# A change to a kernel

A Trainium2 kernel in raw Bass. Each change is traced through the code before it is run; then its result is given, and at the end why.

## The inputs

From the reference program:

~~~python
kernel_name = 'mk_conv_attn_hybrid_d2_conv_nchw512_r4_95f944'
~~~

The reference program's inputs, by name, type and shape:

~~~text
x: float32 [16, 128, 16, 16]
L0_conv_K_w: float32 [49, 128]
L0_conv_K_b: float32 [49]
L0_conv_conv0_w: float32 [128, 128]
L0_conv_conv0_b: float32 [128]
L0_conv_ln_w: float32 [128, 7, 7]
L0_conv_ln_b: float32 [128, 7, 7]
L0_conv_conv1_w: float32 [128, 128]
L0_conv_conv1_b: float32 [128]
L1_ffn_router_w: float32 [128, 8]
L1_ffn_router_b: float32 [8]
L1_ffn_w1: float32 [8, 128, 256]
L1_ffn_b1: float32 [8, 256]
L1_ffn_wg: float32 [8, 256, 256]
L1_ffn_bg: float32 [8, 256]
L1_ffn_wv: float32 [8, 256, 256]
L1_ffn_bv: float32 [8, 256]
L1_ffn_w2: float32 [8, 256, 128]
L1_ffn_b2: float32 [8, 128]
~~~

## The kernel

This version passes the check below. Parts that the changes do not touch are left out, as marked.

~~~python
from contextlib import ExitStack
import numpy as np
import concourse.bass as bass
from concourse import mybir
F32 = mybir.dt.float32
BF16 = mybir.dt.bfloat16
F32R = mybir.dt.float32r
U32 = mybir.dt.uint32
I32 = mybir.dt.int32
ALU = mybir.AluOpType
ACT = mybir.ActivationFunctionType
AX = mybir.AxisListType
P = 128
BATCH, C, SIDE_IN, TAPS = 16, 128, 16, 7
HW = SIDE_IN * SIDE_IN
# ... lines 16 to 18 left out
PAIRS = BATCH // 2
CHUNKS = HW // P
TILES = 2 * CHUNKS
PAIR_TOKENS = 2 * HW
TOKENS = BATCH * HW
EXPERTS, HID = 8, 256
# ... lines 25 to 33 left out
ROWS = EXPERTS * REGION + P
ROW = C + 4
SPLIT = 6
HALVES = ((0, SPLIT), (SPLIT, PAIRS))
# ... lines 38 to 41 left out
def constants():
    k = np.arange(P)
    ident = np.eye(P)
    group = (k[:, None] // GROUP == k[None, :] // GROUP) / GROUP
    mean = np.full((P, P), 1.0 / (C * KK))
    before = (k[:, None] < k[None, :]).astype(np.float64)
# ... lines 48 to 50 left out
    pos = np.arange(HW)
# ... lines 52 to 65 left out
    inv = np.zeros((P, 4, HW))
    inv[:WIDE, 0], inv[:WIDE, 1] = re[:, :WIDE].T, im[:, :WIDE].T
    inv[:BOTH, 2], inv[:BOTH, 3] = both(re, -re).T, both(im, im).T
    return {"ident": ident, "group": group, "mean": mean, "before": before,
            "fwd": fwd, "tapf": tapf, "inv": inv.reshape(P, -1)}
WIDTHS = {"ident": P, "group": P, "mean": P, "before": P, "fwd": CHUNKS * (2 * WIDE + BOTH),
          "tapf": 2 * WIDE + 2 * BOTH, "inv": 4 * HW}
STARTS = dict(zip(WIDTHS, np.cumsum([0] + list(WIDTHS.values())).tolist()))
CONST_COLS = sum(WIDTHS.values())
# ... lines 75 to 79 left out
def build(nc, a_in, out):
# ... lines 81 to 85 left out
    with ctx:
        rows_dram = [nc.dram_tensor(f"rows_dram{k}", (ROWS, ROW), F32, kind="Internal").ap() for k in range(2)]
        moe_dram = [nc.dram_tensor(f"moe_dram{k}", (2 * TOKENS, C), F32, kind="Internal").ap() for k in range(2)]
        const = sb("const", [P, CONST_COLS])
        def cst(name):
            return const[:, STARTS[name]:STARTS[name] + WIDTHS[name]]
        ident, group_avg, mean_all = cst("ident"), cst("group"), cst("mean")
# ... lines 93 to 98 left out
        before = sb("before", [P, P], BF16)
# ... lines 100 to 120 left out
        xt = sb("xt", [P, PAIRS, TILES, C])
# ... lines 122 to 134 left out
        kexp = sb("kexp", [P, HW])
        ktot = sb("ktot", [P, 1])
        krec = sb("krec", [P, 1])
        kprob = sb("kprob", [P, HW])
# ... lines 139 to 161 left out
        e_attn = sb("e_attn", [P, 2, CHUNKS, HW])
        asum = sb("asum", [P, 2, CHUNKS])
        arec = sb("arec", [P, 2, CHUNKS])
        t2 = sb("t2", [P, PAIRS, TILES, C])
# ... lines 166 to 172 left out
        iota8 = sb("iota8", [P, EXPERTS])
        dest = sb("dest", [P, PAIRS, TILES, 2], U32)
# ... lines 175 to 183 left out
        base = sb("base", [P, PAIRS + 2, EXPERTS])
# ... lines 185 to 188 left out
        banks = [ctx.enter_context(nc.psum_tensor(f"bank{i}", [P, 512], F32)) for i in range(8)]
        bank_k, bank_t, bank_b, bank_o, bank_s0, bank_s1, bank_d0, bank_d1 = banks
        bank_s = (bank_s0, bank_s1)
        bank_d = (bank_d0, bank_d1)
# ... lines 193 to 198 left out
        ld_c1b, ld_router = sem("ld_c1b"), sem("ld_router")
        ld_w2, ld_b2 = sem("ld_w2"), sem("ld_b2")
        ld_bg = [sem("ld_bg0"), sem("ld_bg1")]
        router_sub, router_done = sem("router_sub"), sem("router_done")
        bgt_psum, bgt_done = sem("bgt_psum"), sem("bgt_done")
        const_ready = sem("const_ready")
        iota_ready = sem("iota_ready")
        gn_step = sem("gn_step")
        gn_mv_done, gn_avg, gn_e2_done = sem("gn_mv_done"), sem("gn_avg"), sem("gn_e2_done")
        gn_avg2, gn_var_done, gn_rstd_done, g_done = sem("gn_avg2"), sem("gn_var_done"), sem("gn_rstd_done"), sem("g_done")
        wmul_psum, whigh_done, wlow_done = sem("wmul_psum"), sem("whigh_done"), sem("wlow_done")
        wdiff_done, wbias_done = sem("wdiff_done"), sem("wbias_done")
        keys_done, gt_psum, gt_done = sem("keys_done"), sem("gt_psum"), sem("gt_done")
        key_step = sem("key_step")
        kshift_done, kexp_done, krec_done, kprob_done = sem("kshift_done"), sem("kexp_done"), sem("krec_done"), sem("kprob_done")
        pt_psum, pt_done, fraw_psum, fraw_done = sem("pt_psum"), sem("pt_done"), sem("fraw_psum"), sem("fraw_done")
        conv0_psum, f0_done, fmean_psum, fcen_done = sem("conv0_psum"), sem("f0_done"), sem("fmean_psum"), sem("fcen_done")
        fsqs_done, fvar_psum, fvar_done, frstd_done = sem("fsqs_done"), sem("fvar_psum"), sem("fvar_done"), sem("frstd_done")
        flw_done, fln_done, frelu_done = sem("flw_done"), sem("fln_done"), sem("frelu_done")
        filt_psum, filt_done = sem("filt_psum"), sem("filt_done")
        ghat_psum, ghat_done = sem("ghat_psum"), sem("ghat_done")
        what_psum, zhat_done = sem("what_psum"), sem("zhat_done")
        prod_done = sem("prod_done")
        conv_psum, t1_done = sem("conv_psum"), sem("t1_done")
        ln_step = sem("ln_step")
        ln_var_done, ln_rstd_done = sem("ln_var_done"), sem("ln_rstd_done")
        z_done, zt_psum, qt_done = sem("z_done"), sem("zt_psum"), sem("qt_done")
        score_psum, e_done = sem("score_psum"), sem("e_done")
        arec_done, attn_psum, t2_done = sem("arec_done"), sem("attn_psum"), sem("t2_done")
        ln2_step = sem("ln2_step")
        ln2_var_done, ln2_rstd_done = sem("ln2_var_done"), sem("ln2_rstd_done")
        z2_done, row2_done, z2t_psum, z2t_done = sem("z2_done"), sem("row2_done"), sem("z2t_psum"), sem("z2t_done")
        logit_psum, logits_done = sem("logit_psum"), sem("logits_done")
        route_step = sem("route_step")
        lshift_done, lexp_done, either_done = sem("lshift_done"), sem("lexp_done"), sem("either_done")
        rank_psum, base_done, pos_done, row_done = sem("rank_psum"), sem("base_done"), sem("pos_done"), sem("row_done")
        sent = [sem("sent0"), sem("sent1")]
        STAGES = 7
        rounds = PAIRS + STAGES - 3
        LAST = PAIRS - 1
# ... lines 239 to 245 stand in the diff
        def stages(i):
            return [p if 0 <= p < PAIRS else None for p in range(i, i - STAGES, -1)]
        def through(i, stage):
            return min(max(i - stage + 1, 0), PAIRS)
        N, A, B, D, E = 0, 1, 2, 4, 5
        CC = 3
        expert_rounds = list(range(1, EXPERTS + 1))
        def experts_through(i):
            return sum(r <= i for r in expert_rounds)
        def expert_in(i):
            return experts_through(i) - 1 if i in expert_rounds else None
        def after(eng, semaphore, count):
            if count > 0:
                eng.wait_ge(semaphore, count)
        with nc.Block() as block:
            @block.sync
            def _(sp):
                def load_x(p):
                    sp.dma_start(xc[:, p % 2, :].rearrange("c (b n) -> c b n", b=2),
                                 a_in["x"][2 * p:2 * p + 2].rearrange("b c n -> c b n")).then_inc(ld_x[p % 2], 16)
                def load_w(e):
                    sp.dma_start(wgv[:, e % 2, :, 0:HID],
                                 a_in["wg"][e].rearrange("(h p) f -> p h f", p=P)).then_inc(ld_w[e % 2], 16)
                    sp.dma_start(wgv[:, e % 2, :, HID:2 * HID],
                                 a_in["wv"][e].rearrange("(h p) f -> p h f", p=P)).then_inc(ld_w[e % 2], 16)
                    sp.dma_start(w1t[:, e % 2, :, :],
                                 a_in["w1t"][e].rearrange("(h p) d -> p h d", p=P)).then_inc(ld_w[e % 2], 16)
                load_x(0)
                sp.dma_start(const[:, 0:STARTS["fwd"]], a_in["const"][:, 0:STARTS["fwd"]]).then_inc(ld_c1, 16)
                sp.dma_start(small[:, :], a_in["small"]).then_inc(ld_c1, 16)
                load_x(1)
                load_w(0)
                sp.dma_start(const[:, STARTS["fwd"]:CONST_COLS], a_in["const"][:, STARTS["fwd"]:CONST_COLS]).then_inc(ld_c2, 16)
                load_w(1)
                def load_bg(e):
                    sp.dma_start(bg_row[0:1, e % 2, :].rearrange("o (r f) -> o r f", f=P),
                                 bgt[4 * e:4 * e + 4, :]).then_inc(ld_bg[e % 2], 16)
                sp.wait_ge(bgt_done, 1)
                load_bg(0)
                load_bg(1)
# ... lines 286 to 290 left out
                for p in range(2, PAIRS):
                    sp.wait_ge(g_done, p - 1)
# ... lines 293 to 295 left out
                    if p < 2 + PAIRS // 2:
# ... lines 297 to 302 left out
            def _(pool):
# ... lines 304 to 306 left out
                pool.iota(iota8[:, :], pattern=[[1, EXPERTS]], base=0, channel_multiplier=0,
                          allow_small_or_imprecise_dtypes=True).then_inc(iota_ready, 1)
                for k in (0, SPLIT + 1):
                    pool.iota(base[:, k, :], pattern=[[REGION, EXPERTS]], base=0, channel_multiplier=0,
                              allow_small_or_imprecise_dtypes=True).then_inc(iota_ready, 1)
                pool.iota(dest[:, :, :, :], pattern=[[TILES, PAIRS], [1, TILES], [TOKENS, 2]],
                          base=0, channel_multiplier=PAIRS * TILES).then_inc(iota_ready, 1)
                pool.wait_ge(iota_ready, 5)
                experts["constants"](pool)
                def dispatch(f, tiles):
                    for t in tiles:
                        for k in range(2):
                            pool.indirect_dma_start(
                                rows_dram[f >= SPLIT], bass.IndirectOffsetOnAxis(ap=slot[:, f % 2, 2 * t + k:2 * t + k + 1], axis=0),
                                row[:, f % 2, t, k, :], None).then_inc(sent[f % 2], 16)
                for i in range(rounds):
# ... lines 323 to 330 left out
                    if n is not None:
                        pool.wait_ge(gn_var_done, n + 1)
                        after(pool, g_done, n - 1)
                        pool.tensor_tensor(gn_rstd[:, n % 2, :], gn_var[:, :], minus_half[:, 0:2], ALU.pow).then_inc(gn_rstd_done, 1)
                    if c is not None:
                        pool.wait_ge(ln_var_done, c + 1)
                        after(pool, z_done, c)
# ... lines 338 to 342 left out
                    if d is not None:
                        pool.wait_ge(ln2_var_done, d + 1)
                        after(pool, z2_done, d)
                        pool.tensor_tensor(ln2_rstd[:, :], ln2_var[:, :], minus_half[:, :], ALU.pow).then_inc(ln2_rstd_done, 1)
                dispatch(LAST - 1, range(1, TILES))
                def last_dispatch(t):
                    pool.wait_ge(row_done, PAIRS)
                    pool.wait_ge(row2_done, PAIRS)
                    dispatch(LAST, range(t, t + 1))
                experts["gpsimd"](pool, last_dispatch)
            @block.scalar
            def _(act):
# ... lines 355 to 360 left out
                def router_input(e):
                    act.wait_ge(z2t_psum, e + 1)
                    after(act, logit_psum, e)
                    act.activation(z2t[:, :], bank_t[:, :], ACT.Copy).then_inc(z2t_done, 1)
# ... lines 365 to 371 left out
                for i in range(rounds):
                    n, a, b, c, d, e, _ = stages(i)
                    x = expert_in(i)
                    if a is not None:
# ... lines 376 to 378 left out
                        act.activation(gt[:, a % 2, :, :].rearrange("p h c -> p (h c)"), bank_t[:, :], ACT.Copy).then_inc(gt_done, 1)
# ... lines 380 to 382 left out
                    if b is not None:
# ... lines 384 to 386 left out
                        for s in range(2):
                            last = act.activation(f0[:, s, :], bank_b[:, s * KK:(s + 1) * KK], ACT.Identity, bias=c0_b,
# ... lines 389 to 397 left out
                    if d is not None:
                        act.wait_ge(zt_psum, d + 1)
                        after(act, score_psum, 2 * d)
                        act.activation(qt[:, :], bank_t[:, :], ACT.Tanh).then_inc(qt_done, 1)
# ... lines 402 to 407 left out
                    if a is not None:
                        act.wait_ge(kshift_done, a + 1)
                        after(act, kprob_done, a)
                        act.activation(kexp[:, :], bank_k[:, 0:HW], ACT.Exp, bias=kshift[:, 0:1], accum_out=ktot[:, 0:1]).then_inc(kexp_done, 1)
# ... lines 412 to 414 left out
                    if d is not None:
                        after(act, attn_psum, d)
                        after(act, arec_done, d)
                        for s in range(2):
                            act.wait_ge(score_psum, 2 * d + s + 1)
                            for h in range(CHUNKS):
                                act.activation(e_attn[:, s, h, :], bank_s[s][:, h * HW:(h + 1) * HW], ACT.Exp,
# ... lines 422 to 427 left out
                    if a is not None:
                        act.wait_ge(pt_psum, a + 1)
                        after(act, fraw_psum, a)
                        act.activation(pt[:, :, :].rearrange("p h k -> p (h k)"), bank_k[:, HW:2 * HW], ACT.Copy).then_inc(pt_done, 1)
# ... lines 432 to 434 left out
                    if a is not None:
                        act.wait_ge(fraw_psum, a + 1)
                        after(act, conv0_psum, a - 1)
                        act.activation(fraw[:, a % 2, :, :], bank_k[:, 0:2 * KKP].rearrange("p (s k) -> p s k", s=2)[:, :, 0:KK],
# ... lines 439 to 442 left out
                experts["scalar"](act, lambda: router_input(LAST), lambda: second_row(LAST), lambda: weights_exp(LAST))
            @block.vector
            def _(dve):
# ... lines 446 to 485 left out
                def rest_products(c):
                    dve.wait_ge(ghat_done, 2 * c + 2)
                    dve.wait_ge(what_psum, 2 * c + 2)
                    dve.tensor_tensor(zhat[0:BOTH, 2:4, :], bank_d1[0:BOTH, :].rearrange("p (r c) -> p r c", r=2),
                                      spread(ghat[0:BOTH, c % 2, 2, :], 1, 2), ALU.mult).then_inc(zhat_done, 1)
                def rows_of(e):
# ... lines 492 to 497 left out
                    last.then_inc(z2_done, 1)
                def logits_of(e):
                    source = bank_t if e == LAST else bank_b
# ... lines 501 to 514 left out
                def chosen_of(e):
                    dve.wait_ge(route_step, 7 * e + 2)
                    for t in range(TILES):
                        last = dve.tensor_tensor(chosen[:, t, :, :], spread(iota8[:, :], 1, 2),
# ... lines 519 to 532 left out
                def positions_of(e):
                    source = bank_t if e == LAST else bank_b
                    dve.wait_ge(rank_psum, e + 1)
                    after(dve, base_done, e)
                    dve.tensor_tensor(base[:, base_at(e) + 1, :], base[:, base_at(e), :], source[:, 96:96 + EXPERTS], ALU.add).then_inc(base_done, 1)
                    dve.tensor_tensor(pos[:, :, :], source[:, 64:96].rearrange("p (t e) -> p t e", t=TILES),
                                      spread(base[:, base_at(e), :], 1, TILES), ALU.add).then_inc(pos_done, 1)
# ... lines 540 to 550 left out
                def last_pair(j):
                    if j == 2:
                        rows_of(LAST)
                    if j == 10:
                        logits_of(LAST)
                    if j == 11:
                        best_of(LAST)
                    if j == 12:
                        best_index_of(LAST)
                    if j == 13:
                        chosen_of(LAST)
                    if j == 14:
                        either_of(LAST)
                    if j == 16:
                        exp_sum_of(LAST)
                    if j == 17:
                        exp_reciprocal_of(LAST)
                    if j == 18:
                        weights_of(LAST)
                    if j == 19:
                        positions_of(LAST)
                    if j == 20:
                        chosen_positions_of(LAST)
                    if j == 21:
                        slots_of(LAST)
                    if j == 22:
                        slot_indices_of(LAST)
# ... lines 578 to 585 left out
                for i in range(rounds):
                    n, a, b, c, d, e, _ = stages(i)
# ... lines 588 to 590 left out
                        dve.tensor_copy(before[:, :], cst("before")).then_inc(const_ready, 1)
# ... lines 592 to 596 left out
                    if b is not None:
                        dve.wait_ge(fmean_psum, b + 1)
                        after(dve, fsqs_done, b)
                        dve.tensor_tensor(fcen[:, :, :], f0[:, :, :], spread(bank_b[:, 128:130], 2, KK), ALU.subtract).then_inc(fcen_done, 1)
                    if a is not None:
                        dve.wait_ge(keys_done, a + 1)
                        dve.reduce_max(kmax[:, :], bank_k[:, 0:HW], AX.X).then_inc(key_step, 1)
# ... lines 604 to 625 left out
                    if n is not None:
                        dve.wait_ge(ld_x[n % 2], 16 * (n // 2 + 1))
                        for s in range(2):
                            last = dve.bn_stats(gn_raw[:, n % 2, s, :], xc[:, n % 2, s * HW:(s + 1) * HW])
# ... lines 630 to 648 left out
                    if b is not None:
                        dve.wait_ge(fvar_psum, b + 1)
                        dve.tensor_scalar(fvar[:, :], bank_b[:, 132:134], EPS, None, ALU.add).then_inc(fvar_done, 1)
                    if e is not None:
                        either_of(e)
                        exp_sum_of(e)
                        if e == LAST - 1:
# ... lines 656 to 660 left out
                    if n is not None:
                        dve.wait_ge(gn_avg, n + 1)
                        dve.tensor_tensor(gn_dev[:, :], gn_mv[:, n % 2, :, 0], bank_d1[:, 0:2], ALU.subtract).then_inc(gn_step, 1)
                        dve.tensor_copy(gn_mean[:, n % 2, :], bank_d1[:, 0:2])
# ... lines 665 to 682 left out
                    if c is not None:
# ... lines 684 to 686 left out
                        dve.tensor_tensor(t1[:, c % 2, :, :].rearrange("p t c -> p (t c)"), bank_o[:, :],
# ... lines 688 to 690 left out
                    if n is not None:
                        dve.wait_ge(gn_avg2, n + 1)
                        dve.tensor_scalar(gn_var[:, :], bank_d1[:, 4:6], EPS, None, ALU.add).then_inc(gn_var_done, 1)
# ... lines 694 to 698 left out
                    if n is not None:
# ... lines 700 to 702 left out
                        for s in range(2):
                            last = dve.tensor_scalar(gbuf[:, n % 2, s * HW:(s + 1) * HW], xc[:, n % 2, s * HW:(s + 1) * HW],
                                                     gn_mean[:, n % 2, s:s + 1], gn_rstd[:, n % 2, s:s + 1],
                                                     ALU.subtract, ALU.mult)
                        last.then_inc(g_done, 1)
                    if d is not None:
                        dve.wait_ge(e_done, 4 * (d + 1))
                        dve.reciprocal(arec[:, :, :], asum[:, :, :]).then_inc(arec_done, 1)
                    if e is not None:
                        slots_of(e)
                    if b is not None:
                        if b == 0:
                            dve.wait_ge(ld_c1b, 16)
                        dve.wait_ge(filt_psum, b + 1)
                        after(dve, what_psum, 2 * b)
                        dve.tensor_tensor(filt[:, :, :], bank_b[0:KK, 256:512].rearrange("k (s c) -> k s c", s=2),
                                          spread(c1_b[:, :], 1, 2), ALU.add).then_inc(filt_done, 1)
                    if e is not None:
                        slot_indices_of(e)
                    if c is not None:
                        dve.wait_ge(ln_rstd_done, c + 1)
                        after(dve, attn_psum, c - 1)
                        for t in range(TILES):
                            last = dve.tensor_scalar(z[:, c % 2, t, :], t1[:, c % 2, t, :], ln_mv[:, t, 0:1], ln_rstd[:, t:t + 1],
                                                     ALU.subtract, ALU.mult)
                        last.then_inc(z_done, 1)
                    if d is not None:
                        dve.wait_ge(arec_done, d + 1)
                        dve.wait_ge(attn_psum, d + 1)
                        for t in range(TILES):
                            h, s = divmod(t, 2)
                            last = dve.scalar_tensor_tensor(t2[:, d, t, :], bank_o[:, t * C:(t + 1) * C], arec[:, s, h:h + 1],
                                                            t1[:, d % 2, t, :], ALU.mult, ALU.add)
                        last.then_inc(t2_done, 1)
                        dve.wait_ge(t2_done, d + 1)
                        layer_norm_stats(t2[:, d], ln2_raw, ln2_mv, ln2_var, ln2_step, ln2_var_done, d)
                    if e == SPLIT - 1:
                        experts["tables"](dve, 0)
                    if x is not None and a is None:
                        weight_bias(x)
                        low_part(x)
                    if i == 0:
                        dve.wait_ge(bgt_psum, 1)
                        dve.tensor_copy(bgt[:, :], bank_b[0:EXPERTS * 4, 0:P]).then_inc(bgt_done, 1)
                    if expert_in(i + 1) is not None:
                        weight_differences(expert_in(i + 1))
                experts["vector"](dve, last_pair)
# ... lines 750 to 755 stand in the diff
                            last = pe.matmul(bank_s[r // 2][0:tile_rows[r], r % 2 * 2 * C:(r % 2 + 1) * 2 * C],
                                             fwd[:, h, tile_cols[r]], gt[:, b % 2, h, :],
# ... lines 758 to 766 stand in the diff
                def router(i, e):
# ... lines 768 to 777 stand in the diff
                def ranks(i, e):
                    bank = bank_t if e == LAST else bank_b
                    if e == 0:
                        pe.wait_ge(const_ready, 1)
                    pe.wait_ge(either_done, e + 1)
                    after(pe, fvar_done, through(i, B))
                    for t in range(TILES):
                        for u in range(t):
                            pe.matmul(bank[:, 64 + t * EXPERTS:64 + (t + 1) * EXPERTS], ones[:, :], either[:, u, :], start=(u == 0), stop=False)
                        pe.matmul(bank[:, 64 + t * EXPERTS:64 + (t + 1) * EXPERTS], before[:, :], either[:, t, :], start=(t == 0), stop=True)
                    for u in range(TILES):
                        last = pe.matmul(bank[:, 96:96 + EXPERTS], ones[:, :], either[:, u, :], start=(u == 0), stop=(u == TILES - 1))
                    last.then_inc(rank_psum, 1)
                def attention(i, d):
                    pe.wait_ge(e_done, 4 * (d + 1))
                    after(pe, t1_done, through(i, CC))
                    after(pe, t2_done, d)
                    for h in range(CHUNKS):
                        for s in range(2):
                            for k in range(CHUNKS):
                                last = pe.matmul(bank_o[:, (h * 2 + s) * C:(h * 2 + s + 1) * C], e_attn[:, s, k, h * P:(h + 1) * P],
# ... lines 799 to 808 stand in the diff
                    last.then_inc(zt_psum, 1)
                def expert_weights(i, x):
                    pe.wait_ge(wdiff_done, x + 1)
                    after(pe, prod_done, through(i, CC))
                    after(pe, wlow_done, x)
                    for h in range(2):
                        last = pe.matmul(bank_d0[:, :], w1d[:, h, :], wgv[:, x % 2, h, :], start=(h == 0), stop=(h == 1))
                    last.then_inc(wmul_psum, 1)
                for i in range(rounds):
# ... lines 818 to 827 stand in the diff
                                                    gbuf[:, a % 2, s * HW + h * P:s * HW + (h + 1) * P], ident)
                        last.then_inc(gt_psum, 1)
                        after(pe, fraw_done, a)
                        for s in range(2):
                            last = pe.matmul(bank_k[s * KKP:(s + 1) * KKP, 0:HW], kw_t, gbuf[:, a % 2, s * HW:(s + 1) * HW], start=True, stop=True)
                        last.then_inc(keys_done, 1)
                    if x is not None and b is None and a is not None:
                        expert_weights(i, x)
                    if b is not None:
                        pe.wait_ge(fraw_done, b + 1)
                        after(pe, filt_done, b)
                        after(pe, pos_done, through(i - 1, E))
                        pe.matmul(bank_b[:, 0:2 * KK], c0_t, fraw[:, b % 2, :, :].rearrange("p s k -> p (s k)"), start=True, stop=True).then_inc(conv0_psum, 1)
                    if c is not None:
                        pe.wait_ge(filt_done, c + 1)
                        if c == 0:
                            pe.wait_ge(ld_c2, 16)
                        after(pe, prod_done, c)
                        after(pe, zhat_done, 2 * c)
                        after(pe, wlow_done, experts_through(i - 1))
                        for r in range(4):
                            last = pe.matmul(bank_d[r // 2][0:tile_rows[r], r % 2 * 2 * C:(r % 2 + 1) * 2 * C],
                                             tapf[0:KK, tile_cols[r]], filt[:, :, :].rearrange("k s c -> k (s c)"),
                                             start=True, stop=True)
# ... lines 852 to 857 stand in the diff
                        if b == 0:
                            pe.wait_ge(ld_c2, 16)
                        after(pe, ghat_done, 2 * b)
                        after(pe, e_done, 4 * through(i - 1, D))
                        features_spectrum(b, (0, 1))
                    if b is not None:
                        features_spectrum(b, (2,))
                    if d is not None:
                        features_of_z(i, d)
# ... lines 867 to 875 stand in the diff
                                                 qt[:, s * HW:(s + 1) * HW], start=True, stop=True)
                            last.then_inc(score_psum, 1)
                    if e is not None and b is None:
                        router_input(i, e)
                        router(i, e)
# ... lines 881 to 892 stand in the diff
                        last.then_inc(pt_psum, 1)
                    if n is not None:
                        pe.wait_ge(gn_mv_done, n + 1)
                        after(pe, zhat_done, 2 * through(i, CC))
                        pe.matmul(bank_d1[:, 0:2], group_avg, gn_mv[:, n % 2, :, 0], start=True, stop=True).then_inc(gn_avg, 1)
                    if c is not None:
                        pe.wait_ge(zhat_done, 2 * (c + 1))
                        after(pe, t2_done, through(i - 1, D))
                        after(pe, t1_done, c)
                        for h in range(CHUNKS):
                            for r in range(4):
                                last = pe.matmul(bank_o[:, h * 2 * C:(h + 1) * 2 * C], inv[0:tile_rows[r], r, h * P:(h + 1) * P],
                                                 zhat[0:tile_rows[r], r, :], start=(r == 0), stop=(r == 3))
                        last.then_inc(conv_psum, 1)
                    if d is not None and c is None:
                        attention(i, d)
                    if i == rounds - 1:
                        experts["table_columns"](pe, 0)
# ... lines 911 to 916 stand in the diff
                        pe.wait_ge(pt_done, a + 1)
                        pe.wait_ge(gt_done, a + 1)
                        for s in range(2):
                            for h in range(CHUNKS):
                                last = pe.matmul(bank_k[:, s * KKP:(s + 1) * KKP], gt[:, a % 2, h, s * C:(s + 1) * C],
                                                 pt[:, h, s * KKP:(s + 1) * KKP], start=(h == 0), stop=(h == CHUNKS - 1))
                        last.then_inc(fraw_psum, 1)
                    if d is not None and c is not None:
                        attention(i, d)
                    if b is not None:
                        pe.wait_ge(frelu_done, b + 1)
                        after(pe, pos_done, through(i, E))
                        for s in range(2):
                            last = pe.matmul(bank_b[0:KK, 256 + s * C:256 + (s + 1) * C], frelu[:, s, :], c1_t, start=True, stop=True)
                        last.then_inc(filt_psum, 1)
                    if x is not None and a is None:
                        expert_weights(i, x)
                    if i == 0:
                        pe.wait_ge(ld_bias, 32)
                        pe.transpose(bank_b[0:EXPERTS * 4, 0:P], bgv[:, :], ident).then_inc(bgt_psum, 1)
                    if i == 1:
                        pe.wait_ge(bgt_done, 1)
                def last_pair(j):
                    if j == 5:
                        router_input(rounds, LAST)
                    if j == 8:
                        router(rounds, LAST)
                    if j == 17:
                        ranks(rounds, LAST)
                    if j == 28:
                        experts["table_columns"](pe, 1)
# ... lines 948 to 953 stand in the diff
    A = COUNTS[0]
    NTHR = SPLIT * PAIR_TOKENS // P
    ZERO = EXPERTS * REGION
    region = sb("region", [P, E])
    threshold = sb("threshold", [P, NTHR])
    channel = sb("channel", [P, 1])
    channel_rows = sb("channel_rows", [P, 1])
    iota9 = sb("iota9", [P, E + 1])
    count = sb("count", [P, E])
    more = sb("more", [P, E, NTHR])
    nblk = sb("nblk", [P, E])
    upto = sb("upto", [P, E, E])
    cumt = sb("cumt", [P, E, E])
    cum = sb("cum", [P, E])
    cum_before = sb("cum_before", [P, E])
    offset = sb("offset", [P, E + 1])
    past = sb("past", [P, E])
    expert = sb("expert", [P, 1])
    offs = sb("offs", [P, E + 1])
    start = sb("start", [P, 1])
    block_row = sb("block_row", [P, 1])
    block_expert = sb("block_expert", [P, 1])
    table = sb("table", [1, 2, 2, P], I32)
    pad_at = sb("pad_at", [1, 2, E], I32)
    pad_row = sb("pad_row", [P, ROW])
    warm = sb("warm", [P, 1])
    xs = sb("xs", [P, U, ROW])
    x_high = sb("x_high", [P, 2, P], F32R)
    x_low = sb("x_low", [P, 2, P], F32R)
    silu = sb("silu", [P, 2, HID])
    gated = sb("gated", [P, 2, HID])
    gatedt = sb("gatedt", [P, 2, HID])
    ys = sb("ys", [P, U, C])
    in_wgv = g["wgv"].rearrange("p a b f -> p (a b f)").rearrange("p (b t c) -> p b t c", t=TILES, c=C)
    in_z, in_exp = g["z"], g["e_attn"].rearrange("p s h n -> p s (h n)").rearrange("p s (t c) -> p s t c", c=C)
    y_second = [in_wgv[:, 0], in_wgv[:, 1], in_wgv[:, 2], in_wgv[:, 3], in_z[:, 0], in_z[:, 1], in_exp[:, 0], in_exp[:, 1]]
    bank_k, bank_t, bank_b, bank_o, bank_s0, bank_s1, bank_d0, bank_d1 = banks
    bank_x, bank_h, bank_g, bank_y = (bank_k, bank_d0), (bank_s0, bank_s1), bank_o, (bank_b, bank_d1)
    names = ("consts triangle pads_sent zeros_sent pad_at_ready chain "
             "block_ready table_psum table_ready "
             "xt_psum xhigh_done xlow_done h_psum silu_done gated_done gt_psum gt_done y_psum ys_done "
             "sum1_done sum_done stored").split()
    S = {n: sem("moe_" + n) for n in names}
    xs_loaded = [sem(f"moe_xs_loaded{u}") for u in range(U)]
    ys_sent = [sem(f"moe_ys_sent{u}") for u in range(U)]
    y_loaded = [sem(f"moe_y_loaded{p}") for p in range(PAIRS)]
# ... lines 1000 to 1003 left out
    def constants_(pool):
        pool.memset(pad_row[:, :], 0.0)
        pool.iota(region[:, :], pattern=[[REGION, E]], base=0, channel_multiplier=0, allow_small_or_imprecise_dtypes=True)
        pool.iota(threshold[:, :], pattern=[[P, NTHR]], base=0, channel_multiplier=0, allow_small_or_imprecise_dtypes=True)
        pool.iota(channel[:, :], pattern=[[0, 1]], base=0, channel_multiplier=1, allow_small_or_imprecise_dtypes=True)
        pool.iota(channel_rows[:, :], pattern=[[0, 1]], base=0, channel_multiplier=P, allow_small_or_imprecise_dtypes=True)
        pool.iota(iota9[:, :], pattern=[[1, E + 1]], base=0, channel_multiplier=0, allow_small_or_imprecise_dtypes=True)
        pool.iota(offset[:, E:E + 1], pattern=[[0, 1]], base=ZERO, channel_multiplier=-P,
                  allow_small_or_imprecise_dtypes=True).then_inc(S["consts"], 1)
        pool.wait_ge(S["consts"], 1)
        pool.iota(pad_row[:, C + 1:C + 2].bitcast(U32), pattern=[[0, 1]], base=SKIP, channel_multiplier=1).then_inc(S["consts"], 1)
        pool.wait_ge(S["consts"], 2)
        for k in range(2):
            pool.dma_start(rows_dram[k][ZERO:ZERO + P, :], pad_row[:, :]).then_inc(S["zeros_sent"], 16)
    def gpsimd(pool, last_dispatch):
        for j in range(NB):
            u = j % U
            pool.wait_ge(S["ys_done"], j + 1)
            pool.indirect_dma_start(moe_dram[half_of(j)], bass.IndirectOffsetOnAxis(ap=xs[:, u, C + 1:C + 2].bitcast(U32), axis=0),
# ... lines 1023 to 1026 left out
    def load_result(queue, p, k):
        halves = moe_dram[p >= SPLIT].rearrange("(k n p t) c -> k n p (t c)", k=2, n=P, t=TILES)
        into = y_second[p] if k else y_first[:, p, :, :]
        queue.dma_start(into.rearrange("n t c -> n (t c)"), halves[k, :, p]).then_inc(y_loaded[p], 16)
    def all_sent(queue, count):
        for u in range(U):
            queue.wait_ge(ys_sent[u], 16 * len(range(u, count, U)))
# ... lines 1034 to 1036 left out
    def sync(sp):
        def write_pads(k, some):
            sp.wait_ge(S["pad_at_ready"], k + 1)
            sp.wait_ge(S["consts"], 2)
            for e in some:
                row0 = sp.value_load(pad_at[0:1, k, e:e + 1], min_val=0, max_val=ZERO)
                sp.dma_start(rows_dram[k][bass.ds(row0, P), :], pad_row[:, :]).then_inc(S["pads_sent"], 16)
# ... lines 1044 to 1050 left out
        for j in range(NB):
# ... lines 1052 to 1060 left out
            sp.dma_start(xs[:, u, :], rows_dram[half_of(j)][bass.ds(row0, P), :]).then_inc(xs_loaded[u], 16)
# ... lines 1062 to 1070 left out
        for p in range(SPLIT, PAIRS):
            load_result(sp, p, 0)
        for p in range(SPLIT, PAIRS):
            store(sp, p)
        sp.wait_ge(S["stored"], 16 * PAIRS)
    def scalar(act, transposed_rows, second_row, weights_exp):
# ... lines 1077 to 1083 left out
        for j in range(NB):
# ... lines 1085 to 1087 left out
            act.activation(silu[:, j % 2, :], bank_h[j % 2][:, 0:HID], ACT.Silu).then_inc(S["silu_done"], 1)
# ... lines 1089 to 1098 left out
        for p in range(SPLIT, PAIRS):
            load_result(act, p, 1)
    def triangle(dve):
        dve.wait_ge(g["iota_ready"], 5)
        dve.tensor_tensor(upto[:, :, :], spread(iota8[:, :], 2, E), spread(iota8[:, :], 1, E), ALU.is_ge).then_inc(S["triangle"], 1)
    def tables(dve, k, part=None):
        n = [9 * k + 3 * (part or 0)]
        final = base[:, SPLIT if k == 0 else PAIRS + 1, :]
# ... lines 1107 to 1110 left out
        if part in (None, 0):
# ... lines 1112 to 1115 left out
            then(dve.tensor_tensor(count[:, :], final, region[:, :], ALU.subtract))
            then(dve.tensor_tensor(more[:, :, :], spread(count[:, :], 2, NTHR), spread(threshold[:, :], 1, E), ALU.is_gt))
# ... lines 1118 to 1130 left out
    def table_columns(pe, k):
        bank = bank_t if k else bank_k
        pe.wait_ge(S["block_ready"], k + 1)
        if k == 0:
            pe.wait_ge(g["keys_free"], PAIRS)
        else:
            pe.wait_ge(g["rank_free"], PAIRS)
        pe.transpose(bank[0:1, 0:P], block_row[:, :], ident)
        pe.transpose(bank[0:1, P:2 * P], block_expert[:, :], ident).then_inc(S["table_psum"], 1)
    def table_copy(dve, k):
        bank = bank_t if k else bank_k
        dve.wait_ge(S["table_psum"], k + 1)
        dve.tensor_copy(table[:, k, :, :].rearrange("o r j -> o (r j)"), bank[0:1, 0:2 * P]).then_inc(S["table_ready"], 1)
    def vector(dve, last_pair):
# ... lines 1145 to 1149 left out
        def scale(j):
            u = j % U
            e = dve.value_load(table[0:1, half_of(j), 1, entry(j):entry(j) + 1], min_val=0, max_val=E - 1)
            dve.wait_ge(S["y_psum"], j + 1)
            if j >= U:
                dve.wait_ge(ys_sent[u], 16 * (j // U))
            dve.scalar_tensor_tensor(ys[:, u, :], b2_all[:, bass.ds(e * C, C)], xs[:, u, C:C + 1], bank_y[j % 2][:, 0:C],
                                     ALU.mult, ALU.add).then_inc(S["ys_done"], 1)
        def first_sum(p):
            dve.wait_ge(y_loaded[p], 16 * 2)
            dve.tensor_tensor(t2[:, p, :, :], t2[:, p, :, :], y_first[:, p, :, :], ALU.add).then_inc(S["sum1_done"], 1)
        def second_sum(p):
            dve.wait_ge(S["sum1_done"], p + 1)
            dve.tensor_tensor(y_second[p], t2[:, p, :, :], y_second[p], ALU.add).then_inc(S["sum_done"], 1)
        low_part(0)
        for j in range(NB):
            if j < NB - 1:
                low_part(j + 1)
            dve.wait_ge(S["silu_done"], j + 1)
            dve.scalar_tensor_tensor(gated[:, j % 2, :], bank_h[j % 2][:, HID:2 * HID], xs[:, j % U, C:C + 1], silu[:, j % 2, :],
                                     ALU.mult, ALU.mult).then_inc(S["gated_done"], 1)
            if j >= 2:
                scale(j - 2)
            last_pair(j)
            p, k = divmod(j - (NB - 2 * SPLIT - 4), 2)
            if 0 <= p < SPLIT:
                if k == 0:
                    first_sum(p)
                else:
                    second_sum(p)
        scale(NB - 2)
        scale(NB - 1)
        for p in range(SPLIT, PAIRS):
            first_sum(p)
            second_sum(p)
    def tensor(pe, last_pair):
        pe.wait_ge(g["wlow_done"], E)
        pe.wait_ge(g["ld_w2"], 16)
        pe.wait_ge(S["table_ready"], 1)
        def expert_of(j):
            return pe.value_load(table[0:1, half_of(j), 1, entry(j):entry(j) + 1], min_val=0, max_val=E - 1)
# ... lines 1191 to 1201 stand in the diff
        def hidden_low(j, e):
            pe.wait_ge(S["xlow_done"], j + 1)
            pe.matmul(bank_h[j % 2][:, :], x_low[:, j % 2, :], w_high[:, bass.ds(e * (2 * HID), 2 * HID)], start=False, stop=True).then_inc(S["h_psum"], 1)
        def gated_transpose(j):
            if j == 0:
                pe.wait_ge(g["attn_free"], PAIRS)
            pe.wait_ge(S["gated_done"], j + 1)
            if j > 0:
                pe.wait_ge(S["gt_done"], j)
            for h in range(2):
                last = pe.transpose(bank_g[:, h * P:(h + 1) * P], gated[:, j % 2, h * P:(h + 1) * P], ident)
            last.then_inc(S["gt_psum"], 1)
        def down(j, e):
            if j == 0:
                pe.wait_ge(g["rank_free"], PAIRS - 1)
            pe.wait_ge(S["gt_done"], j + 1)
            if j >= 2:
                pe.wait_ge(S["ys_done"], j - 1)
            for h in range(2):
                last = pe.matmul(bank_y[j % 2][:, 0:C], gatedt[:, j % 2, h * P:(h + 1) * P], w2_all[:, bass.ds(e * (2 * C) + h * C, C)],
                                 start=(h == 0), stop=(h == 1))
            last.then_inc(S["y_psum"], 1)
        known = {0: expert_of(0)}
        x_transpose(0)
        for j in range(NB):
            if j < NB - 1:
                x_transpose(j + 1)
            hidden_high(j, known[j])
            if j < NB - 1:
                known[j + 1] = expert_of(j + 1)
            hidden_low(j, known[j])
            if j > 0:
                gated_transpose(j - 1)
            if j > 1:
                down(j - 2, known[j - 2])
            last_pair(j)
        gated_transpose(NB - 1)
        down(NB - 2, known[NB - 2])
        down(NB - 1, known[NB - 1])
    return {"constants": constants_, "gpsimd": gpsimd, "sync": sync, "scalar": scalar, "triangle": triangle,
            "tables": tables, "table": table_copy, "table_columns": table_columns, "vector": vector, "tensor": tensor}
def kernel(**inputs):
# ... lines 1244 to 1246 left out
    x = f["x"].reshape(BATCH, C, HW)
# ... lines 1248 to 1258 left out
    const = constants()
    arrays = {
        "x": x,
        "xt": x.reshape(PAIRS, 2, C, CHUNKS, P).transpose(4, 0, 3, 1, 2).reshape(P, PAIRS, TILES, C),
        "const": np.concatenate([const[n] for n in WIDTHS], 1).astype(np.float32),
# ... lines 1264 to 1277 left out
    out = nc.dram_tensor("out", (P, PAIRS, TILES, C), F32, kind="ExternalOutput").ap()
    build(nc, aps, out)
    got = run_bass_kernel_spmd(nc, [{"in_" + k: v for k, v in arrays.items()}], core_ids=[0]).results[0]["out"]
    got = got.reshape(P, PAIRS, CHUNKS, 2, C).transpose(1, 3, 4, 2, 0)
    return got.reshape(BATCH, C, SIDE_IN, SIDE_IN)
~~~

## The check

Each version is built for the chip and then run in the instruction-level simulator with its race detector on. The run must end, and the outputs must be finite and agree with the reference within bounds. A version can fail by a data race, a semaphore race, a deadlock, NaN or inf, wrong values, a read of memory that it has not written, or a refusal by the build. The simulator fills memory that was never written with NaN and refuses most reads of bytes that still belong to an earlier tile.

## Change 1, to the kernel above

~~~diff
--- before.py
+++ after.py
@@ -239,7 +239,7 @@
         def base_at(e):
             return e if e < SPLIT else e + 1
         experts = expert_programs(sb, sem, out, dict(
-            rows_dram=rows_dram, moe_dram=moe_dram, ident=ident, iota8=iota8, base=base,
+            rows_dram=rows_dram, moe_dram=moe_dram, ident=ident, ident_mean=const[:, 0:2 * P], iota8=iota8, base=base,
             b2_all=b2_all, w_high=w_high, w_low=w_low, w2_all=w2_all, t2=t2, first=xt, banks=banks, sent=sent, ld_w2=ld_w2, ld_b2=ld_b2,
             minus_half=minus_half, base_done=base_done, iota_ready=iota_ready, wlow_done=wlow_done, z2t_done=z2t_done,
             wgv=wgv, z=z, e_attn=e_attn, gt_free=e_done, conv_free=zhat_done, attn_free=t2_done, rank_free=pos_done, keys_free=fraw_done))
@@ -750,6 +750,9 @@
             @block.tensor
             def _(pe):
                 pe.wait_ge(ld_c1, 32)
+                def keep_busy(bank, count):
+                    for _ in range(count):
+                        pe.matmul(bank, ident, const[:, 0:2 * P], start=True, stop=True)
                 def features_spectrum(b, tiles):
                     for r in tiles:
                         for h in range(CHUNKS):
@@ -758,9 +761,11 @@
                                              start=(h == 0), stop=(h == CHUNKS - 1))
                     last.then_inc(ghat_psum, 1)
                 def router_input(i, e):
-                    pe.wait_ge(z2_done, e + 1)
                     after(pe, gt_done, through(i, A))
                     after(pe, qt_done, through(i, D))
+                    if e >= PAIRS - 3 and e < LAST:
+                        keep_busy(bank_t[:, 0:2 * P], 3)
+                    pe.wait_ge(z2_done, e + 1)
                     for t in range(TILES):
                         last = pe.transpose(bank_t[:, t * P:(t + 1) * P], row[:, e % 2, t, 0, 0:C], ident)
                     last.then_inc(z2t_psum, 1)
@@ -768,10 +773,12 @@
                     bank = bank_t if e == LAST else bank_b
                     if e == 0:
                         pe.wait_ge(router_done, 1)
-                    pe.wait_ge(z2t_done, e + 1)
                     after(pe, fcen_done, through(i, B))
                     after(pe, filt_done, through(i - 1, B))
                     after(pe, pos_done, e)
+                    if e >= PAIRS - 3 and e < LAST:
+                        keep_busy(bank[:, 2 * P:4 * P], 2)
+                    pe.wait_ge(z2t_done, e + 1)
                     for t in range(TILES):
                         last = pe.matmul(bank[:, t * EXPERTS:(t + 1) * EXPERTS], z2t[:, t * P:(t + 1) * P], router_d[:, :], start=True, stop=True)
                     last.then_inc(logit_psum, 1)
@@ -799,10 +806,12 @@
                                                  z[:, d % 2, k * 2 + s, :], start=(k == 0), stop=(k == CHUNKS - 1))
                     last.then_inc(attn_psum, 1)
                 def features_of_z(i, d):
-                    pe.wait_ge(z_done, d + 1)
                     after(pe, gt_done, through(i, A))
                     after(pe, z2t_done, through(i - 1, E))
                     after(pe, qt_done, d)
+                    if d == LAST:
+                        keep_busy(bank_t[:, 0:2 * P], 8)
+                    pe.wait_ge(z_done, d + 1)
                     for t in range(TILES):
                         h, s = divmod(t, 2)
                         last = pe.transpose(bank_t[:, s * HW + h * P:s * HW + (h + 1) * P], z[:, d % 2, t, :], ident)
@@ -818,10 +827,12 @@
                     n, a, b, c, d, e, _ = stages(i)
                     x = expert_in(i)
                     if a is not None:
-                        pe.wait_ge(g_done, a + 1)
                         after(pe, gt_done, a)
                         after(pe, qt_done, through(i - 1, D))
                         after(pe, z2t_done, through(i - 1, E))
+                        if a < 4:
+                            keep_busy(bank_t[:, 0:2 * P], (6, 0, 0, 4)[a])
+                        pe.wait_ge(g_done, a + 1)
                         for h in range(CHUNKS):
                             for s in range(2):
                                 last = pe.transpose(bank_t[:, h * 2 * C + s * C:h * 2 * C + (s + 1) * C],
@@ -852,6 +863,8 @@
                             if r % 2:
                                 last.then_inc(what_psum, 1)
                     if b is not None:
+                        if b == 0:
+                            keep_busy(bank_b[:, 2 * P:4 * P], 2)
                         pe.wait_ge(f0_done, b + 1)
                         pe.matmul(bank_b[:, 128:130], mean_all, fsum[:, :], start=True, stop=True).then_inc(fmean_psum, 1)
                         pe.wait_ge(gt_done, b + 1)
@@ -867,9 +880,11 @@
                     if e is not None and b is not None:
                         router_input(i, e)
                     if d is not None:
-                        pe.wait_ge(qt_done, d + 1)
                         after(pe, ghat_done, 2 * through(i, B))
                         after(pe, e_done, 4 * d)
+                        if b is None:
+                            keep_busy(bank_s[0][:, 0:2 * P], 2)
+                        pe.wait_ge(qt_done, d + 1)
                         for s in range(2):
                             for h in range(CHUNKS):
                                 last = pe.matmul(bank_s[s][:, h * HW:(h + 1) * HW], qt[:, s * HW + h * P:s * HW + (h + 1) * P],
@@ -881,12 +896,16 @@
                     if e is not None and b is not None:
                         router(i, e)
                     if b is not None:
+                        if b < 2:
+                            keep_busy(bank_b[:, 2 * P:4 * P], 3)
                         pe.wait_ge(fsqs_done, b + 1)
                         after(pe, logits_done, through(i, E))
                         pe.matmul(bank_b[:, 132:134], mean_all, fsqs[:, :], start=True, stop=True).then_inc(fvar_psum, 1)
                     if x is not None and b is not None and a is not None:
                         expert_weights(i, x)
                     if a is not None:
+                        if a == 0:
+                            keep_busy(bank_k[:, HW:HW + 2 * P], 9)
                         pe.wait_ge(kprob_done, a + 1)
                         for h in range(CHUNKS):
                             last = pe.transpose(bank_k[:, HW + h * P:HW + (h + 1) * P], kprob[:, h * P:(h + 1) * P], ident)
@@ -911,6 +930,8 @@
                     if e is not None:
                         ranks(i, e)
                     if n is not None:
+                        if c is None:
+                            keep_busy(bank_d1[:, 2 * P:4 * P], (2, 2, 8)[i])
                         pe.wait_ge(gn_e2_done, n + 1)
                         pe.matmul(bank_d1[:, 4:6], group_avg, gn_e2[:, :], start=True, stop=True).then_inc(gn_avg2, 1)
                     if a is not None:
@@ -948,6 +969,7 @@
                 experts["tensor"](pe, last_pair)
 def expert_programs(sb, sem, out, g):
     rows_dram, moe_dram, ident, banks = g["rows_dram"], g["moe_dram"], g["ident"], g["banks"]
+    ident_mean = g["ident_mean"]
     iota8, base, w_high, w_low, w2_all, t2, y_first = g["iota8"], g["base"], g["w_high"], g["w_low"], g["w2_all"], g["t2"], g["first"]
     b2_all = g["b2_all"]
     E, NB, U = EXPERTS, BLOCKS, RING
@@ -1191,11 +1213,13 @@
         def x_transpose(j):
             if j == 1:
                 pe.wait_ge(g["conv_free"], 2 * PAIRS)
+            if j == 0:
+                pe.wait_ge(g["gt_free"], 4 * PAIRS)
+                for _ in range(10):
+                    pe.matmul(bank_h[1][:, 0:2 * P], ident, ident_mean, start=True, stop=True)
             pe.wait_ge(xs_loaded[j % U], 16 * (j // U + 1))
             pe.transpose(bank_x[j % 2][:, 0:P], xs[:, j % U, 0:C], ident).then_inc(S["xt_psum"], 1)
         def hidden_high(j, e):
-            if j == 0:
-                pe.wait_ge(g["gt_free"], 4 * PAIRS)
             pe.wait_ge(S["xhigh_done"], j + 1)
             pe.matmul(bank_h[j % 2][:, :], x_high[:, j % 2, :], w_high[:, bass.ds(e * (2 * HID), 2 * HID)], start=True, stop=False)
             pe.matmul(bank_h[j % 2][:, :], x_high[:, j % 2, :], w_low[:, bass.ds(e * (2 * HID), 2 * HID)], start=False, stop=False)
~~~

### Trace

1. The diff, hunk by hunk.
- The `experts` dict gains `ident_mean=const[:, 0:2 * P]`, which is read in `expert_programs`.
- `keep_busy(bank, count)` is new. It issues matmuls with stationary `ident` and moving `const[:, 0:256]`, `start=True, stop=True`, and signals no semaphore.
- `router_input`: `z2_done` is waited later, with 3 fillers in `bank_t[:, 0:256]` for e = 5, 6.
- `router`: `z2t_done` is waited later, with 2 fillers in `bank[:, 256:512]` for e = 5, 6.
- `features_of_z`: `z_done` is waited later, with 8 fillers in `bank_t` for d = 7.
- Stage a: `g_done` is waited later, with 6 or 4 fillers in `bank_t` for a = 0, 3.
- Stage b: 2 fillers in `bank_b[:, 256:512]` before `f0_done` (b = 0), and 3 before `fsqs_done` (b = 0, 1).
- Scores: `qt_done` is waited later, with 2 fillers in `bank_s[0]` when b is None.
- Stage a, before `kprob_done`: 9 fillers in `bank_k[:, 256:512]` for a = 0.
- Stage n, before `gn_e2_done`: (2, 2, 8) fillers in `bank_d1[:, 256:512]`.
- `x_transpose(0)`: the `gt_free` wait moves here from `hidden_high`, with 10 fillers in `bank_h[1]`.

2. Are the operands legal and written? `pe.wait_ge(ld_c1, 32)` covers `const[:, 0:STARTS["fwd"]]`, which is 512 columns, and `small`. Columns 0:256 are `ident` and `group`. The output is 256 fp32 per partition, 1 KiB, inside one bank. Nothing here reads unwritten bytes. The name `ident_mean` misdescribes `group`, but the products are discarded.

3. Can the fillers in `bank_t` destroy live data? The rounds number 12, with a = i-1, b = i-2, c = i-3, d = i-4, e = i-5.
- a = 0, i = 1: all three `after` counts are 0, and no printed reader of `bank_t` exists yet.
- a = 3, i = 4: `gt_done` >= 3 covers the last copy, and neither `qt` nor `z2t` has begun.
- d = 7, i = 11: `gt_done` >= 8, `z2t_done` >= through(10, 5) = 6 and `qt_done` >= 7 cover all three readers.
- e = 5, i = 10: b is None, so `router_input` follows the scores. `qt_done` >= 7 holds, and `features_of_z` has already waited `z2t_done` >= 5.
- e = 6, i = 11: the same holds with 8 and 6. The transposes that follow rewrite all 512 columns. Closed.

4. Router filler, e = 5, i = 10. The waits before it are `fcen_done` >= 8, `filt_done` >= through(9, 2) = 8 and `pos_done` >= 5. The chain f0, fcen, fvar, filt on pair 7 has ended, and the fifth positions read has ended. For e = 6 the counts are 8, 8 and 6. No reader of `bank_b` is active. Closed at bank level too.

5. Scores filler, i = 10, d = 6: `ghat_done` >= 16 and `e_done` >= 24 come first; i = 11 gives 16 and 28. All readers of `bank_s0` are finished. Closed by `after(pe, e_done, 4 * d)`.

6. `x_transpose(0)`: `gt_free` is `e_done`, and 4 * PAIRS = 32 covers every read of `bank_s1`. Could the moved wait deadlock? The 32nd `e_done` comes from the round loop on the scalar queue, fed by scores that PE issued in its own loop, before `tensor` starts. `hidden_high(0)` follows `x_transpose(0)` in PE order, so it keeps the guard. Closed.

7. Do the delayed data waits cause a hang? `z2_done`, `z2t_done`, `z_done`, `g_done` and `qt_done` keep their values. The waits now ahead of them preceded the same PE work before, and the fillers wait on nothing. No cycle arises.

8. Stage b fillers, i = 2, b = 0. PE issues conv0 into `bank_b[:, 0:2 * KK]` with `.then_inc(conv0_psum, 1)`. c is None, so the printed part of stage c falls away. The `bgt` reader is covered by `pe.wait_ge(bgt_done, 1)` in round 1. ACT then runs, for s in 0, 1, `act.activation(f0[:, s, :], bank_b[:, s * KK:(s + 1) * KK], ...)`. The fillers `keep_busy(bank_b[:, 2 * P:4 * P], 2)` stand before `pe.wait_ge(f0_done, b + 1)`. Is anything on PE between conv0 and them that waits for f0? The waits printed there, `ghat_done` >= 0 and `e_done` >= 0, are empty, and the spectrum work goes to `bank_s`. `ld_c2` is a load that says nothing of f0. The columns differ, 256:512 against 0:98, so no value is overwritten. The bank and all four quadrants are the same.

9. Does the difference in columns close it? The Trainium skill's PSUM page says that a TensorE write and a ScalarE or VectorE access to one bank and quadrant at one time raise PSUM_COLLISION, disjoint columns included, and that guarding is by bank and quadrant, not address. The passing code guards that way. The fvar matmul writes 132:134 but waits `logits_done`, whose reads are logits at 0:32. conv0 writes 0:98 but waits `filt_done`, whose reads are 256:512. The step 8 filler has no such guard.

10. Fillers before `fsqs_done`, b = 0 and 1. DVE's fcen reads `bank_b[:, 128:130]` after `fmean_psum`. The filler precedes the wait that would imply `fcen_done`. At i = 2 and 3 e is None, so `router` and its `fcen_done` wait do not run either. The same fault can occur. The filt bytes are safe: at i = 3 conv0 waited `filt_done` >= 1.

11. Fillers in `bank_k`, a = 0, i = 1. The keys went to `bank_k[:, 0:HW]`. DVE's `reduce_max(kmax, bank_k[:, 0:HW])` and ACT's `kexp` read them, and both end before `kprob_done`. Nine fillers into 256:512 stand before that wait, and nothing printed between the keys matmuls and them waits on either read. This bank is open to both readers.

12. Fillers in `bank_d1`, i = 0, 1, 2. `gn_avg` announces columns 0:2, and DVE's `gn_dev` and `gn_mean` read them. `keep_busy(bank_d1[:, 2 * P:4 * P], (2, 2, 8)[i])` precedes `gn_e2_done`. With c, d and e None and x None at i = 0, nothing printed between `gn_avg` and these two matmuls waits for DVE. This is the earliest unordered pair, in round 0. The index is in range because c is None with n present only for i = 0, 1, 2.

13. Do the fillers harm accumulation? `start=True` clears the written bits of the whole bank. `bank_d1`, `bank_b` and `bank_k` have no open group at these points, since each printed group ends with `stop=True` before the filler. Values survive apart from the collision.

14. Weighing. Steps 3 to 7 close through bank-wide waits. Steps 8 and 10 to 12 leave PE writes and ACT or DVE reads of one bank unordered, with round 0's `bank_d1` first. Finite values would be right byte for byte, so a check that looked only at overlapping bytes would let this version through, and that is the main doubt. By the bank rule the forecast is a PSUM bank conflict, reported as a data race.

Verdict before the run: it fails with a data race (chance of passing: 45 in 100).

### Result

The version failed with a data race.

~~~text
PsumBankConflict: PSUM bank conflict (core 0): DVE READ(bank7) and the earlier PE WRITE(bank7) both use PSUM bank 7, partitions 0-31, and nothing orders them: the earlier instruction is PE instruction #3 and engine DVE is only synchronized with PE instructions through #1.
Prior Instruction I-6106 :  PE Matmult out=[dt.float32@bank7_set+256:[[512, 128], [1, 256]]] in=[dt.float32@const_set:[[2758, 128], [1, 256]], dt.float32@const_set:[[2758, 128], [1, 128]]] start_tensor_calc=True stop_tensor_calc=True tile_size=(128, 128) tile_position=(0, 0) 
Current Instruction I-3079 : DVE TensorTensor wait:S[gn_avg]>=1 out=[dt.float32@gn_dev_set:[[2, 128], [1, 2]]] in=[dt.float32@gn_mv_set:[[8, 128], [2, 2]], dt.float32@bank7_set:[[512, 128], [1, 2]]] op=AluOpType.subtract  update:S[gn_step]++1
~~~

## Trying a fix

Step 12 found this: bank7 is `bank_d1`, PE #3 is a filler writing from column 256, and DVE's `gn_dev` read follows `gn_avg`, PE #1. Steps 8, 10 and 11 name siblings. All four need a readerless bank; `bank_o` is first used by round 3's conv.

~~~diff
--- before.py
+++ after.py
@@ -865,5 +865,5 @@
                     if b is not None:
                         if b == 0:
-                            keep_busy(bank_b[:, 2 * P:4 * P], 2)
+                            keep_busy(bank_o[:, 0:2 * P], 2)
                         pe.wait_ge(f0_done, b + 1)
                         pe.matmul(bank_b[:, 128:130], mean_all, fsum[:, :], start=True, stop=True).then_inc(fmean_psum, 1)
@@ -898,5 +898,5 @@
                     if b is not None:
                         if b < 2:
-                            keep_busy(bank_b[:, 2 * P:4 * P], 3)
+                            keep_busy(bank_o[:, 0:2 * P], 3)
                         pe.wait_ge(fsqs_done, b + 1)
                         after(pe, logits_done, through(i, E))
@@ -906,5 +906,5 @@
                     if a is not None:
                         if a == 0:
-                            keep_busy(bank_k[:, HW:HW + 2 * P], 9)
+                            keep_busy(bank_o[:, 0:2 * P], 9)
                         pe.wait_ge(kprob_done, a + 1)
                         for h in range(CHUNKS):
@@ -932,5 +932,5 @@
                     if n is not None:
                         if c is None:
-                            keep_busy(bank_d1[:, 2 * P:4 * P], (2, 2, 8)[i])
+                            keep_busy(bank_o[:, 0:2 * P], (2, 2, 8)[i])
                         pe.wait_ge(gn_e2_done, n + 1)
                         pe.matmul(bank_d1[:, 4:6], group_avg, gn_e2[:, :], start=True, stop=True).then_inc(gn_avg2, 1)
~~~

The redirected fillers run in rounds 0 to 3, and the last, for b = 1, stands before round 3's conv matmuls in PE order. DVE's first printed read of `bank_o` makes `t1`, likely behind `conv_psum`. The conv starts with `start=True`, so filler data and bits do not matter. No count or allocation changes. The remaining fillers have bank-wide waits. The risk is a left-out user of `bank_o` or a conflict hidden by the first. Chance of passing: 91 in 100.

The patched version passed the check.

The run confirms that the four redirected fillers pass together; no hunk was tested alone, and the patched version was not run on a chip. The patch cures the fault and gives up nothing of the change. "All four need a readerless bank" is too strong: waits for the reads would also order them. "The remaining fillers have bank-wide waits" fails at a = 0, where all three counts are 0. `conv_psum` before `t1` is a guess at left-out lines.

## Why change 1 failed

The deciding rule is on the Trainium skill's PSUM page and in the message: order is needed per bank and quadrant, and disjoint columns do not help. Before the change, the next PE write to `bank_d1` after the `gn_avg` matmul in round 0 stood behind `pe.wait_ge(gn_e2_done, n + 1)`. By the page a chip is harmed too: an overlap raises PSUM_COLLISION, and colliding reads mostly get wrong data.

The trace in hindsight. Step 12 decided it and holds. One detail of step 8 is false: the waits on `ld_c2`, `ghat_done` and `e_done` and the spectrum work stand after the fillers and after `pe.wait_ge(f0_done, b + 1)`, not between conv0 and the fillers. Its conclusion does not rest on them, since nothing printed between conv0 and the fillers waits for f0. Step 14's doubt, a check of overlapping bytes only, is settled: the checker reported two accesses to disjoint columns of one bank and quadrant. Its remark that steps 3 to 7 close through bank-wide waits is also false for a = 0 in step 3: all three counts there are 0, and that filler is clear only because nothing has yet read `bank_t`.

The further conflicts of steps 8, 10 and 11 (`bank_b`, `bank_k`) were not run to a message, since the run stopped first. The patched version has none of them: those fillers go to `bank_o` in rounds 1 to 3, ahead of the first conv matmuls on the same in-order PE queue. The fillers cleared in steps 3 to 6 stand unchanged in the patched version.

To carry over. When dummy matmuls are put ahead of a wait to keep TensorE busy, list every ScalarE and VectorE read or write still open at that point in any column of the target bank, in the quadrants that the dummies write, because unused columns of the same bank and quadrant give no protection.
